# A change to a kernel

A Trainium2 kernel in raw Bass. Each change is traced through the code before it is run; then its result is given, and at the end why.

## The inputs

The reference program's inputs, by name, type and shape:

~~~text
x: float32 [2, 512, 128]
ctx_768: float32 [2, 154, 96]
L0_attn_w_attn: float32 [128, 384]
L0_attn_w_proj: float32 [128, 128]
L0_attn_lambda_q1: float32 [4]
L0_attn_lambda_q2: float32 [4]
L0_attn_lambda_k1: float32 [4]
L0_attn_lambda_k2: float32 [4]
L0_attn_gamma: float32 [8]
L0_xattn_Wq: float32 [128, 1024]
L0_xattn_Wk: float32 [96, 1024]
L0_xattn_Wv: float32 [96, 1024]
L0_xattn_Wo: float32 [1024, 128]
L0_xattn_bo: float32 [128]
L0_ffn_Wr: float32 [128, 8]
L0_ffn_br: float32 [8]
L0_ffn_Wi: float32 [8, 128, 512]
L0_ffn_bi: float32 [8, 512]
L0_ffn_Wg: float32 [8, 128, 512]
L0_ffn_bg: float32 [8, 512]
L0_ffn_Wo: float32 [8, 512, 128]
L0_ffn_bo: float32 [8, 128]
L0_ffn_gamma: float32 [8, 128]
L0_ffn_beta: float32 [8, 128]
~~~

## The kernel

This version passes the check below. Parts that the changes do not touch are left out, as marked.

~~~python
from contextlib import ExitStack
import numpy as np
import concourse.bass as bass
from concourse import mybir
F32 = mybir.dt.float32
F32R = mybir.dt.float32r
BF16 = mybir.dt.bfloat16
I32 = mybir.dt.int32
ALU = mybir.AluOpType
ACT = mybir.ActivationFunctionType
AX = mybir.AxisListType
P = 128
NB, TB, D = 2, 512, 128
T = NB * TB
QT, NT = TB // P, T // P
HD = 4
SH = D // HD
GH = 4
NG = SH // GH
STEPS = NB * NG
# ... lines 21 to 24 left out
HEAD_ROWS = HD * COMBOS
LAMBDA_INIT = 0.2
RMS_EPS, LN_EPS, EXPERT_EPS = 1e-5, 1e-5, 1e-12
XH, XD, KC, DE = 16, 64, 154, 96
XCOLS = XH * KC
XT = -(-XCOLS // P)
XPAD = XT * P
HPC = 3
XCH = -(-XH // HPC)
# ... lines 34 to 41 stand in the diff
EXP_PARTS = [[(j, j, 1, j * P) for j in range(QT)], [(0, 1, 3, 0), (2, 3, 1, 3 * P)], [(1, 2, 2, 0)]]
EXP_WIDTH = [TB, TB, TB // 2]
UNITS = 3 * GH
HEAD_COLS = sum(EXP_WIDTH)
VALUE_BLOCKS = sorted((j, t, k, TB * part + col) for part, blocks in enumerate(EXP_PARTS) for j, t, k, col in blocks)
VALUE_AT = [2, 3, 5, 6, 8, 9, 10]
# ... lines 48 to 53 stand in the diff
def decoder_layer(nc, A, out):
    ctx = ExitStack()
    with ctx:
        def sb(name, shape, dt=F32):
            return ctx.enter_context(nc.sbuf_tensor(name, shape, dt))
        def sem(name):
            return ctx.enter_context(nc.semaphore(name))
        def cut(region, start, *dims):
            n = int(np.prod(dims))
            v = region[:, start:start + n]
            if len(dims) == 1:
                return v
            names = "abcd"[:len(dims)]
            sizes = {a: d for a, d in zip(names, dims)}
            return v.rearrange(f"p ({' '.join(names)}) -> p {' '.join(names)}", **sizes)
        columns = sb("columns", [P, 2 * P + 2 * NE * FT + NE + 1])
        ident = cut(columns, 0, P)
# ... lines 71 to 80 left out
        identb = sb("identb", [P, P], BF16)
# ... lines 82 to 85 left out
        small = sb("small", [P, 6, NT * XH])
# ... lines 87 to 91 left out
        vblock = cut(early, 0, NB, XT, 130)
        w_raw1 = cut(early, 0, 2, F)
        xres = cut(early, 1024, 2, TB)
        weighted = cut(early, 2048, NT, D)
        acc = cut(early, 3072, NT, D)
        stacks = sb("stacks", [P, 4, 2, TB], BF16)
        indicator = stacks[0:32, :, :, :].rearrange("p a b c -> p (a b c)")[:, 0:XPAD]
        probs = sb("probs", [P, 10240])
# ... lines 100 to 106 stand in the diff
        res = [cut(probs, 8192 + 1024 * n, NT, D) for n in range(2)]
        v_now = sb("v_now", [P, 2, QT, 2, 32])
        v_all = sb("v_all", [P, STEPS, QT, 16])
        w_raw0 = v_all[:, :, :, :].rearrange("p a b c -> p (a b c)").rearrange("p (a b) -> p a b", a=2)
        x2_both = sb("x2_both", [P, 2 * T])
# ... lines 112 to 114 left out
        x2 = cut(x2_both, 0, NT, D)
        x2T = cut(x2_both, 1024, T)
        out_t = [sb(f"out_t{n}", [P, TB]) for n in range(2)]
        neg_max = sb("neg_max", [P, 2, GH, QT])
        neg_maxb = sb("neg_maxb", [P, 2, 2, GH, QT], BF16)
        max_rows = sb("max_rows", [32, 2, P], BF16)
        wqT = sb("wqT", [P, XH // 2, D])
        attn = wqT[:, :, :].rearrange("p a b -> p (a b)").rearrange("p (s i c) -> p s i c", s=STEPS, i=QT)
# ... lines 123 to 128 stand in the diff
        wk = wkv[0:DE, 0:XH * XD]
        wv = wkv[0:DE + 1, XH * XD:].rearrange("p (h d) -> p h d", h=XH)
        xattnT = wkv[:, 0:2048].rearrange("p (n k t) -> p n k t", n=2, k=XH // 2)
        wo = sb("wo", [P, XH // 2, D])
        x1 = sb("x1", [P, NT, D])
# ... lines 134 to 138 left out
        x1T = sb("x1T", [P, 2, T], F32R)
        x2Tr = sb("x2Tr", [P, 2, T], F32R)
# ... lines 141 to 143 left out
        wo_e = sb("wo_e", [P, 2, FT, D])
        rows_e = sb("rows_e", [P, 2, 2, D])
        bgh = sb("bgh", [P, NE, FT])
        gamma_beta = sb("gamma_beta", [2 * NE, D])
# ... lines 148 to 157 stand in the diff
            "rows_loaded0", "rows_loaded1", "written0", "written1", "loaded_x1", "loaded_tok", "loaded_wv",
            "loaded_x", "loaded_attn", "loaded_const", "loaded_cross", "loaded_gate", "loaded_rows",
            "ones_ready", "pads_ready", "qk_ready", "v_ready", "v_copied", "high_ready", "parts_ready", "written",
            "kt_ready", "kt_copied", "fold_ready", "fold_high", "fold_low",
            "max_ready", "max_taken", "neg_high", "neg_low", "rows_ready", "rows_copied",
# ... lines 163 to 178 left out
        def bodies(eng, body, first=2):
            for i in range(-2, first):
                body(i, i, 0)
            with eng.Fori(0, 3) as turn:
                for c in range(first, first + 4):
                    body(turn * 4 + c, c, turn)
            for i in range(first + 12, STEPS + 2):
                body(i, i, 0)
# ... lines 187 to 193 left out
        def _(sp):
            sp.dma_start(w_attn, A["w_attn"]).then_inc(S["loaded_x"], 16)
            sp.dma_start(xT[:, 0:TB], A["xT"][:, 0:TB]).then_inc(S["loaded_x"], 16)
            sp.dma_start(xT[:, TB:T], A["xT"][:, TB:T]).then_inc(S["loaded_x1"], 16)
            sp.wait_ge(S["pads_ready"], 6)
            sp.dma_start(ctx_pad[0:DE, :, P:P + KC], A["ctxT"]).then_inc(S["loaded_cross"], 16)
# ... lines 200 to 202 left out
            def write(b, o, first, step, n, source, done):
                sp.dma_start(rows[b, o][:, first:first + step * (n - 1) + 1:step, :],
                             source.unsqueeze(1).broadcast_to([P, n, TB])).then_inc(done, 16)
# ... lines 206 to 219 left out
            def load_alone(i, c):
                n = (c + 1) % 2
                for h in range(GH):
                    own = slice(HEAD_ROWS * h, HEAD_ROWS * (h + 1))
# ... lines 224 to 227 left out
            sp.dma_start(identb[:, :], A["identb"]).then_inc(S["loaded_const"], 16)
            sp.dma_start(maskb[:, :], A["maskb"]).then_inc(S["loaded_const"], 16)
            sp.dma_start(wqT[:, :, :], A["wqT"].rearrange("(a p) d -> p a d", p=P)).then_inc(S["loaded_cross"], 16)
            sp.wait_ge(S["written0"], writes + 16 * 2 * NB)
            def body(i, c, q):
                if isinstance(i, int) and i == -2:
                    load_stacks(i, c, 2)
                if isinstance(i, int) and i == -1:
                    write_parts(1)
                    sp.dma_start(wv[0:DE, :, 0:XD], A["wv"].rearrange("p (h d) -> p h d", h=XH)).then_inc(S["loaded_wv"], 16)
# ... lines 238 to 253 left out
            sp.wait_ge(S["st_ready"], UNITS * STEPS)
# ... lines 255 to 266 left out
            sp.wait_ge(S["v_staged"], QT * STEPS)
# ... lines 268 to 270 left out
            sp.wait_ge(S["xpv_ready"], NT * XOB)
# ... lines 272 to 278 left out
        def _(act):
# ... lines 280 to 286 left out
            for b in range(NB):
                act.wait_ge(S["v_ready"], b + 1)
                nc.scalar.copy(v_all[:, b * NG:(b + 1) * NG, :, :].rearrange("p g j d -> p j g d"),
                               bank[4 + b][:, :].rearrange("p (j g d) -> p j g d", j=QT, g=NG)).then_inc(S["v_copied"], 1)
            act.dma_start(x_tok[:, :, :], A["x"].rearrange("(n p) d -> p n d", p=P)).then_inc(S["loaded_tok"], 16)
            act.dma_start(wo[:, :, :], A["wo"].rearrange("(k p) d -> p k d", p=P)).then_inc(S["loaded_tok"], 16)
            act.dma_start(gamma_beta[:, :], A["gamma_beta"]).then_inc(S["loaded_tok"], 16)
            act.wait_ge(S["lam_in"], 1)
            nc.scalar.activation(lam[:, 2:4], lam[:, 0:2], ACT.Exp).then_inc(S["lam_exp"], 1)
            for n in range(XH // 2):
                act.wait_ge(S["kt_ready"], n + 1)
                nc.scalar.copy(kT[:, n, :], bank[6 + n % 2][:, 0:NB * KC]).then_inc(S["kt_copied"], 1)
            for n in range(NB * XCH):
                b, c = divmod(n, XCH)
                to, w = fold_heads(0, b, c)
# ... lines 302 to 307 stand in the diff
                    act.wait_ge(S["otr_done"], i - 3)
                nc.scalar.copy(out_t[c % 2][:, :], bank[6][:, :]).then_inc(S["ot_copied"], 1)
            def body(i, c, q):
                if has(i, i):
                    at_least(act, S["pv_done"], i, i - 1)
                    for u in range(UNITS):
                        act.wait_ge(S["st_ready"], UNITS * i + u + 1)
                        h, part = divmod(u, 3)
                        w = EXP_WIDTH[part]
                        nc.scalar.activation(pr[c % 2][:, h, TB * part:TB * part + w], bank[3 + part][:, 0:w],
# ... lines 318 to 366 stand in the diff
            act.wait_ge(S["loaded_attn"], 32)
            def activations(e, half):
                for f in range(FT):
# ... lines 370 to 382 left out
            nc.scalar.copy(coefT[0], bank[6][0:2 * NE, :]).then_inc(S["coefT_copied"], 1)
            nc.scalar.copy(coefT[1], bank[7][0:2 * NE, :]).then_inc(S["coefT_copied"], 1)
# ... lines 385 to 387 left out
        def _(pool):
# ... lines 389 to 398 left out
            def body(i, c, q):
# ... lines 400 to 402 left out
                for h in range(GH):
                    pool.wait_ge(S["exp_done"], UNITS * i + 3 * h + 1)
# ... lines 405 to 411 left out
            def split(e):
# ... lines 413 to 419 left out
                for m in range(2):
                    nc.gpsimd.tensor_tensor(w_split[n][:, 1, m, :], w_raw[n][:, m, :],
                                            w_split[n][:, 0, m, :].bitcast(F32), ALU.subtract).then_inc(S["split_done"], 1)
            def residual(e, half):
                n = 2 * e + half
                if half == 0:
                    pool.wait_ge(S[f"rows_loaded{e % 2}"], 16 * (e // 2 + 1))
                    nc.gpsimd.tensor_tensor(rows_e[:, e % 2, 1, :], rows_e[:, e % 2, 1, :], rows_e[:, e % 2, 1, :],
                                            ALU.add).then_inc(S["rows2_ready"], 1)
# ... lines 429 to 431 left out
                nc.gpsimd.tensor_tensor(xres[:, half, :].rearrange("p (n d) -> p n d", n=QT),
                                        x2d[:, half * QT:(half + 1) * QT, :],
                                        rows_e[:, e % 2, 1:2, :].broadcast_to([P, QT, D]),
                                        ALU.add).then_inc(S["xres_ready"], 1)
            def accumulate(e):
                pool.wait_ge(S["weighted_ready"], e + 1)
                for half in range(2):
                    own = slice(half * QT, (half + 1) * QT)
# ... lines 440 to 460 left out
        def _(dve):
            count = [0]
            def link(ins):
                count[0] += 1
                ins.then_inc(S["dve_step"], 1)
                dve.wait_ge(S["dve_step"], count[0])
            def rsqrt(y, v, tmp):
                link(nc.vector.tensor_scalar(tmp.bitcast(I32), v.bitcast(I32), 1, None, ALU.logical_shift_right))
                link(nc.vector.tensor_scalar(y.bitcast(I32), tmp.bitcast(I32), -1.0, float(0x5F3759DF),
                                             ALU.mult, ALU.add))
                for _ in range(3):
                    link(nc.vector.tensor_tensor(tmp, y, y, ALU.mult))
                    link(nc.vector.scalar_tensor_tensor(out=tmp, in0=tmp, scalar=-0.5, in1=v, op0=ALU.mult, op1=ALU.mult))
                    link(nc.vector.scalar_tensor_tensor(out=y, in0=tmp, scalar=1.5, in1=y, op0=ALU.add, op1=ALU.mult))
# ... lines 475 to 483 left out
            def layer_norm(dst, src, tiles):
                stats = small[:, 0, 0:6 * tiles].rearrange("p (n c) -> p n c", c=6)
                mv = small[:, 1, 0:2 * tiles].rearrange("p (n c) -> p n c", c=2)
                v, y, tmp = small[:, 2, 0:tiles], small[:, 3, 0:tiles], small[:, 4, 0:tiles]
# ... lines 488 to 495 left out
            for b in range(NB):
                for o in range(2):
                    own = slice(b * TB, (b + 1) * TB)
# ... lines 499 to 502 left out
                    nc.vector.tensor_copy(parts[:, o, 1, own], rest[:, o, :]).then_inc(S["parts_ready"], 1)
                    dve.wait_ge(S["parts_ready"], 2 * n + 1)
                    nc.vector.tensor_tensor(parts[:, o, 2, own], rest[:, o, :], parts[:, o, 1, own],
                                            ALU.subtract).then_inc(S["parts_ready"], 1)
# ... lines 507 to 510 left out
            nc.vector.tensor_reduce(lam[:, 0:2], small[:, 0, 0:8].rearrange("p (a d) -> p a d", a=2), AX.X,
                                    ALU.add).then_inc(S["lam_in"], 1)
# ... lines 513 to 517 left out
            for n in range(NB * XCH):
# ... lines 519 to 521 left out
                nc.vector.scalar_tensor_tensor(out=fold_heads(1, b, c)[0],
                                               in0=bank[6 + n % 2][:, 0:w * KC].rearrange("p (h s) -> p h s", h=w),
                                               scalar=0.125, in1=high.bitcast(F32), op0=ALU.mult,
                                               op1=ALU.subtract).then_inc(S["fold_low"], 1)
            nc.vector.memset(fold[:, :, :, XCOLS:XPAD].bitcast(F32), 0.0).then_inc(S["fold_low"], 1)
            def head_math(i, c, u):
                o = bank[7][:, :].rearrange("p (i g d) -> p i g d", i=QT, g=GH)
                val = head_val[:, c % 2, :, :, :]
                if u == 7:
                    dve.wait_ge(S["otr_done"], i - 1)
                    nc.vector.reciprocal(head_inv[:, :, :], o[:, :, :, 8]).then_inc(S["head_inv_done"], 1)
                if u == 8:
                    odd = head_inv[:, :, :].rearrange("p i (h two) -> p (i h) two", two=2)[:, :, 1:2]
                    dve.wait_ge(S["head_inv_done"], i - 1)
                    nc.vector.tensor_scalar(odd, odd, lam[:, 5:6], None, ALU.mult).then_inc(S["head_scaled"], 1)
                if u == 9:
                    dve.wait_ge(S["head_scaled"], i - 1)
                    nc.vector.tensor_tensor(val.rearrange("p i g d -> p (i g) d"),
                                            o[:, :, :, 0:8].rearrange("p i g d -> p (i g) d"),
                                            head_inv[:, :, :].rearrange("p i g -> p (i g)").unsqueeze(2)
                                            .broadcast_to([P, QT * GH, 8]), ALU.mult).then_inc(S["head_taken"], 1)
                if u == 10:
                    pair = val.rearrange("p i (h two) d -> p (i h) two d", two=2)
                    dve.wait_ge(S["head_taken"], i - 1)
                    nc.vector.tensor_tensor(
                        attn[:, bass.ds(i - 2, 1), :, :].rearrange("p s i (h d) -> p (s i h) d", h=2),
                        pair[:, :, 0, :], pair[:, :, 1, :], ALU.add).then_inc(S["head_done"], 1)
            def body(i, c, q):
# ... lines 550 to 552 left out
                for u in range(UNITS):
                    h, part = divmod(u, 3)
                    if has(i, i + 2):
                        dve.wait_ge(S["max_ready"], UNITS * (i + 2) + u + 1)
                        for qt, col in MAX_PARTS[part]:
                            ins = nc.vector.tensor_reduce(m[:, h, qt:qt + 1], bank[part][:, col:col + (qt + 1) * P],
                                                          AX.X, ALU.max, negate=True)
                        ins.then_inc(S["max_taken"], 1)
                    if u == 2 and has(i, i + 1):
                        dve.wait_ge(S["rows_ready"], i + 2)
                        if has(i, i - 1):
# ... lines 564 to 569 stand in the diff
                    dve.wait_ge(S["max_taken"], UNITS * (i + 3))
                    nc.vector.tensor_copy(neg_maxb[:, c % 2, 0, :, :], m).then_inc(S["neg_high"], 1)
# ... lines 572 to 643 stand in the diff
                                             x1[:, own, :], ALU.add))
                layer_norm(x2[:, own, :], x2[:, own, :], QT).then_inc(S["x2_ready"], 1)
                dve.wait_ge(S["x2T_high"], b + 1)
                nc.vector.tensor_tensor(x2Tr[:, 1, b * TB:(b + 1) * TB], bank[6 + b][:, :],
                                        x2Tr[:, 0, b * TB:(b + 1) * TB].bitcast(F32),
                                        ALU.subtract).then_inc(S["x2T_low"], 1)
            dve.wait_ge(S["xtr_ready"], 2 * NT)
            dve.wait_ge(S["x2_ready"], NB)
            nc.vector.tensor_scalar(x2d, x2, 2.0, None, ALU.mult).then_inc(S["applied"], 1)
            nc.vector.tensor_scalar(bgh[:, :, :], bg, 0.5, None, ALU.mult).then_inc(S["bgh_ready"], 1)
# ... lines 654 to 661 left out
            nc.vector.tensor_tensor(G[0], G[2], over(row[:, 0, :]), ALU.subtract).then_inc(S["gate_exp_in"], 1)
# ... lines 663 to 683 left out
            v, y, tmp = small[:, 2, 0:NT], small[:, 3, 0:NT], small[:, 4, 0:NT]
            def gated(e, half, f):
# ... lines 686 to 689 left out
                nc.vector.scalar_tensor_tensor(out=hidden[half][:, f, :], in0=gate[:, f, :], scalar=1.0,
                                               in1=gelu[:, f, :], op0=ALU.add, op1=ALU.mult).then_inc(S["hidden_done"], 1)
            def take(e, half):
                n = 2 * e + half
                own = slice(half * QT, (half + 1) * QT)
# ... lines 695 to 697 left out
                nc.vector.tensor_tensor(r[:, own, :], bank[4 + half][:, :].rearrange("p (n d) -> p n d", n=QT),
                                        xres[:, half, :].rearrange("p (n d) -> p n d", n=QT),
                                        ALU.add).then_inc(S["down_taken"], 1)
# ... lines 701 to 742 left out
            for half in range(2):
                own = slice(half * QT, (half + 1) * QT)
# ... lines 745 to 748 left out
        def _(pe):
# ... lines 750 to 763 left out
            for n in range(XH // 2):
                if n >= 2:
                    pe.wait_ge(S["kt_copied"], n - 1)
                nc.tensor.matmul(bank[6 + n % 2][:, 0:NB * KC], wk[:, n * P:(n + 1) * P],
                                 ctx_pad[0:DE, :, P:P + KC], start=True, stop=True).then_inc(S["kt_ready"], 1)
            pe.wait_ge(S["kt_copied"], XH // 2)
# ... lines 770 to 783 left out
            pe.wait_ge(S["fold_low"], NB * XCH)
            pe.wait_ge(S["pads_ready"], 8)
            def max_unit(i, c, q, u):
# ... lines 787 to 790 left out
                own = slice(HEAD_ROWS * h, HEAD_ROWS * (h + 1))
# ... lines 792 to 813 left out
            def value_block(i, c, n):
                j, t, k, col = VALUE_BLOCKS[n]
                p = (c - 1) % 2
                if n == 0:
                    pe.wait_ge(S["masked"], GH * i)
                    pe.wait_ge(S["exp_done"], UNITS * i)
# ... lines 820 to 828 left out
            def body(i, c, q):
                for u in range(UNITS):
                    if has(i, i + 2):
                        max_unit(i, c, q, u)
                    if u == 1 and has(i, i + 1):
                        pe.wait_ge(S["neg_low"], i + 2)
                        nc.tensor.transpose(bank[7][0:32, 0:64].bitcast(BF16),
                                            neg_maxb[:, (c + 1) % 2, :, :, :].rearrange("p a h i -> p (a h i)"),
                                            identb[:, :]).then_inc(S["rows_ready"], 1)
                    if has(i, i):
# ... lines 839 to 844 stand in the diff
                            pe.wait_ge(S["rows_copied"], i + 2)
                        else:
                            pe.wait_ge(S["head_taken"], i - 2)
                        for t in range(QT):
# ... lines 849 to 858 stand in the diff
                for m, k in enumerate(range(3 * g, min(3 * g + 3, XT))):
                    for s in range(2):
                        h = segments(k)[0] + s
                        at = max(P + k * P - KC * h, 0)
                        h = min(h, XH - 1)
                        ins = nc.tensor.matmul(to[:, 130 * m + 65 * s:130 * m + 65 * s + 65],
# ... lines 865 to 912 stand in the diff
                        pe.wait_ge(S["xtr_copied"], 2 * n - 1 + half)
                    if n == QT:
                        pe.wait_ge(S["x2T_low"], 1)
# ... lines 916 to 919 left out
            def cross_projection(n):
                pe.wait_ge(S["xtr_copied"], 2 * n + 2)
                to = bank[n // QT]
                for k in range(XH // 2):
# ... lines 924 to 940 stand in the diff
                    cols = slice(k * P, (k + 1) * P)
                    tok = slice(b * TB, (b + 1) * TB)
                    nc.tensor.matmul(to, fold[:, 0, b, cols], x1T[:, 0, tok], start=True, stop=False)
                    nc.tensor.matmul(to, fold[:, 0, b, cols], x1T[:, 1, tok], start=False, stop=False)
# ... lines 945 to 961 stand in the diff
                                pe.wait_ge(S["xnorm_done"], XOB * (n - 1) + c + 1)
                            at = 65 * (segments(k)[first] % HPO)
                            ins = nc.tensor.matmul(bank[3 + c][:, at:at + 65 * heads],
                                                   xprobs[:, k, t * P:(t + 1) * P],
                                                   vblock[:, b, k, 65 * first:65 * (first + heads)],
                                                   start=c not in started, stop=k == done[c], skip_group_check=True)
# ... lines 968 to 981 stand in the diff
                ins = nc.tensor.matmul(bank[5][:, n * NE:(n + 1) * NE], x2T[:, n * P:(n + 1) * P], wr,
                                       start=True, stop=True)
            ins.then_inc(S["logits_ready"], 1)
# ... lines 985 to 1070 left out
~~~

## The check

Each version is built for the chip and then run in the instruction-level simulator with its race detector on. The run must end, and the outputs must be finite and agree with the reference within bounds. A version can fail by a data race, a semaphore race, a deadlock, NaN or inf, wrong values, a read of memory that it has not written, or a refusal by the build. The simulator fills memory that was never written with NaN and refuses most reads of bytes that still belong to an earlier tile.

## Change 1, to the kernel above

~~~diff
--- before.py
+++ after.py
@@ -34,8 +34,14 @@
 FOLD_HEADS = [slice(2 * HPC * (c // 2) + c % 2, min(2 * HPC * (c // 2 + 1), XH), 2) for c in range(XCH)]
 HPO = 7
 XOB = -(-XH // HPO)
-SECOND_MAX = [[XCH * QT + m for m in range(1, XCH * QT) if m * XT // (XCH * QT) == k] for k in range(XT)]
-MAX_RING, SCORE_RING = [0, 1, 5], [2, 3, 4]
+MAX_RING, SCORE_RING = [[0, 1, 6], [1, 2]], [2, 3, 4]
+NORM_BANK = [2, 5]
+VALUE_MAX = [3, 6, 9, 12, 15, 18]
+TURN_AT, PROJ_AT, X1T_AT = 8, 10, 19
+X2T_AT = 14
+QT_CHUNKS = QT * XCH
+V_GROUPS = -(-XT // 3)
+V_AT = [{u: u - 1 for u in range(1, 8)}, {u: u + 3 for u in range(4, 11)}]
 NE, F = 8, 512
 FT = F // P
 MAX_PARTS = [[(3, 0)], [(2, 0), (0, 3 * P)], [(1, 0)]]
@@ -48,6 +54,7 @@
 def segments(k):
     return [h for h in range(XH) if h * KC < (k + 1) * P and (h + 1) * KC > k * P]
 OUTPUT_RUNS = []
+OUTPUT_LAST = [max(k for k in range(XT) if c in [h // HPO for h in segments(k)]) for c in range(XOB)]
 for _k in range(XT):
     _banks = [h // HPO for h in segments(_k)]
     OUTPUT_RUNS.append([(_banks.index(c), _banks.count(c), c) for c in sorted(set(_banks))])
@@ -100,7 +107,6 @@
         pr = [cut(probs, 5120 * n, GH, HEAD_COLS) for n in range(2)]
         zeros_b = cut(probs, 0, TB // 2).bitcast(BF16)
         xprobs = cut(probs, 0, XT, TB)
-        squares = cut(probs, 0, T)
         hidden = [cut(probs, 2048 * n, FT, TB) for n in range(2)]
         gelu = cut(probs, 4096, FT, TB)
         gate = cut(probs, 6144, FT, TB)
@@ -123,6 +129,7 @@
         kT = sb("kT", [P, XH // 2, NB * KC])
         xattn = kT[:, :, :].rearrange("p a b -> p (a b)")[:, 0:2048].rearrange("p (n c) -> p n c", n=2)
         x2d = kT[:, :, :].rearrange("p a b -> p (a b)")[:, 0:NT * D].rearrange("p (n d) -> p n d", n=NT)
+        turned = [kT[:, :, :].rearrange("p a b -> p (a b)")[:, T + TB * b:T + TB * (b + 1)] for b in range(NB)]
         attn_rms = kT[:, :, :].rearrange("p a b -> p (a b)")[:, 0:T].rearrange("p (n c) -> p n c", n=NT)
         ctx_pad = sb("ctx_pad", [DE + 1, NB, 2 * P + KC])
         wkv = sb("wkv", [P, XH * XD + XH * (XD + 1)])
@@ -148,10 +155,10 @@
         gatew = sb("gatew", [P, 8, NT, NE])
         coef = sb("coef", [P, NT, 2 * NE])
         coefT = [out_t[n][0:2 * NE, :] for n in range(2)]
-        xneg = sb("xneg", [P, 2, XH])
-        xnegb = sb("xnegb", [P, 2, 2, XH], BF16)
+        xneg = sb("xneg", [P, QT, XH])
+        xnegb = sb("xnegb", [P, QT, 2, XH], BF16)
         xneg_rows = sb("xneg_rows", [32, NB, TB], BF16)
-        xmax_free = sb("xrec", [P, 2, XH])
+        rec = small[:, 5, 0:2 * XH].rearrange("p (n h) -> p n h", n=2)
         bank = [ctx.enter_context(nc.psum_tensor(f"bank{n}", [P, TB], F32)) for n in range(8)]
         scratch = nc.dram_tensor("scratch", [NB * D * COMBOS, 2, TB], BF16, kind="Internal").ap()
         S = {n: sem(n) for n in ("zeroed", "head_inv_done", "head_scaled", "head_done", "consts_ready", "wo_loaded0", "wo_loaded1",
@@ -302,6 +309,25 @@
                 act.wait_ge(S["fold_ready"], n + 1)
                 nc.scalar.activation(to, bank[6 + n % 2][:, 0:w * KC].rearrange("p (h s) -> p h s", h=w), ACT.Copy,
                                      scale=0.125).then_inc(S["fold_high"], 1)
+            def copy_cross_v(n):
+                b, g = divmod(n, V_GROUPS)
+                w = min(3, XT - 3 * g)
+                act.wait_ge(S["vb_ready"], n + 1)
+                nc.scalar.copy(vblock[:, b, 3 * g:3 * g + w, :],
+                               bank[n % 2][:, 0:130 * w].rearrange("p (k c) -> p k c", k=w)).then_inc(S["vb_copied"], 1)
+            def copy_turned(b):
+                act.wait_ge(S["attnT_ready"], b + 1)
+                nc.scalar.copy(turned[b], bank[NORM_BANK[b]][:, :]).then_inc(S["attnT_copied"], 1)
+            def copy_x1T(b):
+                act.wait_ge(S["x1T_ready"], b + 1)
+                nc.scalar.copy(x1T[:, 0, b * TB:(b + 1) * TB], bank[NORM_BANK[b]][:, :]).then_inc(S["x1T_high"], 1)
+            def beside(i, u):
+                if isinstance(i, int) and i >= STEPS - 2:
+                    n = V_AT[i - STEPS + 2].get(u)
+                    if n is not None:
+                        copy_cross_v(n)
+                    if (i, u) == (STEPS - 1, 1):
+                        copy_turned(0)
             def take_out(i, c):
                 act.wait_ge(S["pv_done"], i - 1)
                 if not has(i, i):
@@ -318,49 +344,39 @@
                                              ACT.Exp).then_inc(S["exp_done"], 1)
                         if u == 1 and has(i, i - 2):
                             take_out(i, c)
+                        beside(i, u)
                 elif has(i, i - 2):
                     take_out(i, c)
             bodies(act, body)
-            for n in range(NB * 7):
-                b, g = divmod(n, 7)
-                w = min(3, XT - 3 * g)
-                act.wait_ge(S["vb_ready"], n + 1)
-                nc.scalar.copy(vblock[:, b, 3 * g:3 * g + w, :],
-                               bank[n % 2][:, 0:130 * w].rearrange("p (k c) -> p k c", k=w)).then_inc(S["vb_copied"], 1)
+            def copy_max_rows(b):
+                act.wait_ge(S["xrows_ready"], b + 1)
+                nc.scalar.copy(xneg_rows[:, b, :], bank[7][0:32, 0:TB // 2].bitcast(BF16)).then_inc(S["xrows_copied"], 1)
+            def copy_x2T(b):
+                act.wait_ge(S["x2T_ready"], b + 1)
+                nc.scalar.copy(x2T[:, b * TB:(b + 1) * TB], bank[6 + b][:, :]).then_inc(S["x2T_copied"], 1)
+                nc.scalar.copy(x2Tr[:, 0, b * TB:(b + 1) * TB], bank[6 + b][:, :]).then_inc(S["x2T_high"], 1)
+            copy_x1T(0)
             for b in range(NB):
-                act.wait_ge(S["attnT_ready"], b + 1)
-                nc.scalar.copy(out_t[b][:, :], bank[2 + b][:, :]).then_inc(S["attnT_copied"], 1)
-            for b in range(NB):
-                act.wait_ge(S["x1T_ready"], b + 1)
-                nc.scalar.copy(x1T[:, 0, b * TB:(b + 1) * TB], bank[6 + b][:, :]).then_inc(S["x1T_high"], 1)
-            def copy_max_rows(n):
-                act.wait_ge(S["xrows_ready"], n + 1)
-                nc.scalar.copy(xneg_rows[:, n // QT, (n % QT) * P:(n % QT + 1) * P],
-                               bank[6 + n % 2][0:32, 0:64].bitcast(BF16)).then_inc(S["xrows_copied"], 1)
-            for b in range(NB):
-                if b == 0:
-                    for n in range(QT):
-                        copy_max_rows(n)
+                copy_max_rows(b)
                 if b:
                     act.wait_ge(S["xpv_ready"], QT * XOB * b)
                 for k in range(XT):
                     act.wait_ge(S["xst_ready"], XT * b + k + 1)
                     nc.scalar.activation(xprobs[:, k, :], bank[SCORE_RING[(XT * b + k) % 3]][:, :],
                                          ACT.Exp).then_inc(S["xexp_done"], 1)
-                    for m in SECOND_MAX[k]:
-                        if b == 0 and m % XCH == 2 and m // XCH % QT:
-                            copy_max_rows(m // XCH - 1)
-                if b == 0:
-                    copy_max_rows(NT - 1)
+                    if b == 0 and k == TURN_AT:
+                        copy_turned(1)
+                    if b == 0 and k == X1T_AT:
+                        copy_x1T(1)
+                    if b == 1 and k == X2T_AT:
+                        copy_x2T(0)
                 for t in range(QT):
                     n = QT * b + t
                     for half in range(2):
                         act.wait_ge(S["xtr_ready"], 2 * n + half + 1)
                         nc.scalar.copy(xattnT[:, n % 2, 4 * half:4 * half + 4, :],
                                        bank[6 + half][:, :].rearrange("p (k t) -> p k t", k=4)).then_inc(S["xtr_copied"], 1)
-                act.wait_ge(S["x2T_ready"], b + 1)
-                nc.scalar.copy(x2T[:, b * TB:(b + 1) * TB], bank[6 + b][:, :]).then_inc(S["x2T_copied"], 1)
-                nc.scalar.copy(x2Tr[:, 0, b * TB:(b + 1) * TB], bank[6 + b][:, :]).then_inc(S["x2T_high"], 1)
+            copy_x2T(1)
             act.wait_ge(S["gate_exp_in"], 1)
             nc.scalar.activation(gatew[:, 1, :, :], gatew[:, 0, :, :], ACT.Exp).then_inc(S["gate_exp"], 1)
             act.wait_ge(S["bgh_ready"], 1)
@@ -564,6 +580,13 @@
                             dve.wait_ge(shift_loaded[(c - 1) % 4], 16 * SHIFT_ROWS * (turn_of(q, c, -1) + 1))
                         nc.vector.tensor_copy(max_rows[:, (c + 1) % 2, :],
                                               bank[7][0:32, 0:64].bitcast(BF16)).then_inc(S["rows_copied"], 1)
+                    if isinstance(i, int):
+                        if (i, u) == (STEPS - 2, 3):
+                            head_rms(0)
+                        if (i, u) == (STEPS - 1, 3):
+                            first_norm(0)
+                        if (i, u) == (STEPS, 11):
+                            low_part(0)
                     if has(i, i - 2):
                         head_math(i, c, u)
                 if has(i, i + 2):
@@ -572,72 +595,81 @@
                     dve.wait_ge(S["neg_high"], i + 3)
                     nc.vector.tensor_tensor(neg_maxb[:, c % 2, 1, :, :], m, neg_maxb[:, c % 2, 0, :, :],
                                             ALU.subtract).then_inc(S["neg_low"], 1)
-            bodies(dve, body)
-            dve.wait_ge(S["head_done"], STEPS)
-            heads = STEPS * QT * 2
-            ms, v, y, tmp = (small[:, n, 0:heads] for n in (1, 2, 3, 4))
-            flat = wqT[:, :, :].rearrange("p a b -> p (a b)")
-            link(nc.vector.tensor_tensor(squares, flat, flat, ALU.mult))
-            link(nc.vector.tensor_reduce(ms, squares.rearrange("p (n d) -> p n d", d=8), AX.X, ALU.add))
-            link(nc.vector.tensor_scalar(v, ms, 0.125, RMS_EPS, ALU.mult, ALU.add))
-            rsqrt(y, v, tmp)
-            roots = y.rearrange("p (s i h) -> p s i h", s=STEPS, i=QT)
-            for b in range(NB):
+            def head_rms(b):
+                dve.wait_ge(S["head_done"], NG * (b + 1))
+                heads = NG * QT * 2
+                own = slice(b * NG, (b + 1) * NG)
+                ms, v, y, tmp = (small[:, n, 0:heads] for n in (1, 2, 3, 4))
+                flat = wqT[:, :, :].rearrange("p a b -> p (a b)")[:, b * TB:(b + 1) * TB]
+                link(nc.vector.tensor_tensor(turned[b], flat, flat, ALU.mult))
+                link(nc.vector.tensor_reduce(ms, turned[b].rearrange("p (n d) -> p n d", d=8), AX.X, ALU.add))
+                link(nc.vector.tensor_scalar(v, ms, 0.125, RMS_EPS, ALU.mult, ALU.add))
+                rsqrt(y, v, tmp)
+                roots = y.rearrange("p (s i h) -> p s i h", s=NG, i=QT)
                 for t in range(QT):
                     ins = nc.vector.tensor_tensor(
                         attn_rms[:, b * QT + t, :].rearrange("p (g h d) -> p g h d", g=NG, h=2),
-                        attn[:, b * NG:(b + 1) * NG, t, :].rearrange("p g (h d) -> p g h d", h=2),
-                        roots[:, b * NG:(b + 1) * NG, t, :].unsqueeze(3).broadcast_to([P, NG, 2, 8]), ALU.mult)
+                        attn[:, own, t, :].rearrange("p g (h d) -> p g h d", h=2),
+                        roots[:, :, t, :].unsqueeze(3).broadcast_to([P, NG, 2, 8]), ALU.mult)
                 ins.then_inc(S["attn_ready"], 1)
-            dve.wait_ge(S["loaded_tok"], 48)
             def first_norm(b):
                 own = slice(b * QT, (b + 1) * QT)
+                if b == 0:
+                    dve.wait_ge(S["loaded_tok"], 48)
                 dve.wait_ge(S["proj_ready"], b + 1)
-                link(nc.vector.tensor_tensor(x1[:, own, :], bank[4 + b][:, :].rearrange("p (n d) -> p n d", n=QT),
+                link(nc.vector.tensor_tensor(x1[:, own, :], bank[NORM_BANK[b]][:, :].rearrange("p (n d) -> p n d", n=QT),
                                              x_tok[:, own, :], ALU.add))
                 layer_norm(x1[:, own, :], x1[:, own, :], QT).then_inc(S["x1_ready"], 1)
             def low_part(b):
                 dve.wait_ge(S["x1T_high"], b + 1)
-                nc.vector.tensor_tensor(x1T[:, 1, b * TB:(b + 1) * TB], bank[6 + b][:, :],
+                nc.vector.tensor_tensor(x1T[:, 1, b * TB:(b + 1) * TB], bank[NORM_BANK[b]][:, :],
                                         x1T[:, 0, b * TB:(b + 1) * TB].bitcast(F32),
                                         ALU.subtract).then_inc(S["x1T_low"], 1)
-            first_norm(0)
+            bodies(dve, body)
+            def take_maximum(m):
+                n, c = divmod(m, XCH)
+                t = n % QT
+                w = min(HPC, XH - HPC * c)
+                ring = MAX_RING[n // QT]
+                if m == QT * XCH:
+                    dve.wait_ge(S["xrows_ready"], 1)
+                dve.wait_ge(S["xmax_ready"], m + 1)
+                nc.vector.tensor_reduce(xneg[:, t, HPC * c:HPC * c + w],
+                                        bank[ring[m % QT_CHUNKS % len(ring)]][:, 0:w * KC].rearrange("p (h s) -> p h s", s=KC),
+                                        AX.X, ALU.max, negate=True).then_inc(S["xmax_taken"], 1)
+                if c == XCH - 1:
+                    dve.wait_ge(S["xmax_taken"], m + 1)
+                    link(nc.vector.tensor_copy(xnegb[:, t, 0, :], xneg[:, t, :]))
+                    nc.vector.tensor_tensor(xnegb[:, t, 1, :], xneg[:, t, :], xnegb[:, t, 0, :],
+                                            ALU.subtract).then_inc(S["xneg_done"], 1)
+            for m in range(QT_CHUNKS):
+                take_maximum(m)
+            head_rms(1)
             first_norm(1)
-            low_part(0)
-            low_part(1)
-            for n in range(NT):
-                if n >= 2:
-                    dve.wait_ge(S["xrows_ready"], n - 1)
-                for c in range(XCH):
-                    w = min(HPC, XH - HPC * c)
-                    m = XCH * n + c
-                    dve.wait_ge(S["xmax_ready"], m + 1)
-                    nc.vector.tensor_reduce(xneg[:, n % 2, HPC * c:HPC * c + w],
-                                            bank[MAX_RING[m % 3]][:, 0:w * KC].rearrange("p (h s) -> p h s", s=KC),
-                                            AX.X, ALU.max, negate=True).then_inc(S["xmax_taken"], 1)
-                dve.wait_ge(S["xmax_taken"], XCH * (n + 1))
-                link(nc.vector.tensor_copy(xnegb[:, n % 2, 0, :], xneg[:, n % 2, :]))
-                nc.vector.tensor_tensor(xnegb[:, n % 2, 1, :], xneg[:, n % 2, :], xnegb[:, n % 2, 0, :],
-                                        ALU.subtract).then_inc(S["xneg_done"], 1)
+            dve.wait_ge(S["x1T_ready"], NB)
             for t in range(NT):
                 ins = nc.vector.tensor_tensor(x1[:, t, :], x1[:, t, :], bo_bc, ALU.add)
             link(ins)
-            rec = xmax_free
+            low_part(1)
             for b in range(NB):
                 for t in range(QT):
                     n = QT * b + t
                     if n >= 2:
                         dve.wait_ge(S["xtr_ready"], 2 * (n - 1))
-                    for c in range(XOB):
-                        w = min(HPO, XH - HPO * c)
-                        own = slice(HPO * c, HPO * c + w)
-                        dve.wait_ge(S["xpv_ready"], XOB * n + c + 1)
-                        o = bank[3 + c][:, 0:65 * w].rearrange("p (h d) -> p h d", h=w)
-                        link(nc.vector.reciprocal(rec[:, n % 2, own], o[:, :, 64]))
-                        nc.vector.tensor_tensor(xattn[:, n % 2, :].rearrange("p (h d) -> p h d", h=XH)[:, own, :],
-                                                o[:, :, 0:64],
-                                                rec[:, n % 2, own].unsqueeze(2).broadcast_to([P, w, 64]),
-                                                ALU.mult).then_inc(S["xnorm_done"], 1)
+                    for k in range(XT):
+                        if k in OUTPUT_LAST:
+                            c = OUTPUT_LAST.index(k)
+                            w = min(HPO, XH - HPO * c)
+                            own = slice(HPO * c, HPO * c + w)
+                            dve.wait_ge(S["xpv_ready"], XOB * n + c + 1)
+                            o = bank[3 + c][:, 0:65 * w].rearrange("p (h d) -> p h d", h=w)
+                            link(nc.vector.reciprocal(rec[:, n % 2, own], o[:, :, 64]))
+                            nc.vector.tensor_tensor(xattn[:, n % 2, :].rearrange("p (h d) -> p h d", h=XH)[:, own, :],
+                                                    o[:, :, 0:64],
+                                                    rec[:, n % 2, own].unsqueeze(2).broadcast_to([P, w, 64]),
+                                                    ALU.mult).then_inc(S["xnorm_done"], 1)
+                        if b == 0 and k in VALUE_MAX:
+                            take_maximum(QT_CHUNKS + XCH * t + VALUE_MAX.index(k))
                 own = slice(b * QT, (b + 1) * QT)
                 dve.wait_ge(S["xproj_ready"], QT * (b + 1))
                 link(nc.vector.tensor_tensor(x2[:, own, :], bank[b][:, :].rearrange("p (n d) -> p n d", n=QT),
@@ -839,6 +871,7 @@
                         score_unit(i, c, q, u)
                     if has(i, i - 1) and u in VALUE_AT:
                         value_block(i, c, VALUE_AT.index(u))
+                    beside(i, u)
                     if u == 6 and has(i, i - 2):
                         pe.wait_ge(S["ot_copied"], i - 1)
                         if has(i, i + 1):
@@ -849,10 +882,11 @@
                             ins = nc.tensor.transpose(bank[7][:, t * P:(t + 1) * P], out_t[c % 2][:, t * P:(t + 1) * P],
                                                       ident)
                         ins.then_inc(S["otr_done"], 1)
-            bodies(pe, body)
-            pe.wait_ge(S["loaded_wv"], 16)
-            for n in range(NB * 7):
-                b, g = divmod(n, 7)
+            def cross_value_group(n):
+                b, g = divmod(n, V_GROUPS)
+                if n == 0:
+                    pe.wait_ge(S["loaded_wv"], 16)
+                    pe.wait_ge(S["max_taken"], UNITS * STEPS)
                 if n >= 2:
                     pe.wait_ge(S["vb_copied"], n - 1)
                 to = bank[n % 2]
@@ -865,48 +899,68 @@
                                                ctx_pad[:, b, at:at + P],
                                                wv[:, h, :], start=True, stop=True)
                 ins.then_inc(S["vb_ready"], 1)
-            for b in range(NB):
+            def turn_outputs(b):
                 pe.wait_ge(S["attn_ready"], b + 1)
+                if b:
+                    pe.wait_ge(S["exp_done"], UNITS * STEPS)
                 for t in range(QT):
-                    ins = nc.tensor.transpose(bank[2 + b][:, t * P:(t + 1) * P], attn_rms[:, b * QT + t, :], ident)
+                    ins = nc.tensor.transpose(bank[NORM_BANK[b]][:, t * P:(t + 1) * P], attn_rms[:, b * QT + t, :], ident)
                 ins.then_inc(S["attnT_ready"], 1)
+            def project(b):
                 pe.wait_ge(S["attnT_copied"], b + 1)
                 for t in range(QT):
-                    ins = nc.tensor.matmul(bank[4 + b][:, t * D:(t + 1) * D], out_t[b][:, t * P:(t + 1) * P],
+                    ins = nc.tensor.matmul(bank[NORM_BANK[b]][:, t * D:(t + 1) * D], turned[b][:, t * P:(t + 1) * P],
                                            scaled_proj[:, :], start=True, stop=True)
                 ins.then_inc(S["proj_ready"], 1)
-            for b in range(NB):
+            def turn_x1(b):
                 pe.wait_ge(S["x1_ready"], b + 1)
                 for t in range(QT):
-                    ins = nc.tensor.transpose(bank[6 + b][:, t * P:(t + 1) * P], x1[:, b * QT + t, :], ident)
+                    ins = nc.tensor.transpose(bank[NORM_BANK[b]][:, t * P:(t + 1) * P], x1[:, b * QT + t, :], ident)
                 ins.then_inc(S["x1T_ready"], 1)
-            pe.wait_ge(S["vb_copied"], NB * 7)
-            pe.wait_ge(S["x1T_high"], NB)
-            def max_tile_rows(n):
-                pe.wait_ge(S["xneg_done"], n + 1)
-                if n < 2:
-                    pe.wait_ge(S["x1T_low"], NB)
+            def beside(i, u):
+                if not isinstance(i, int):
+                    return
+                if i == STEPS - 1 and u == 1:
+                    turn_outputs(0)
+                if i == STEPS - 1 and u == 3:
+                    project(0)
+                if i in (STEPS - 2, STEPS - 1) and u in V_AT[i - STEPS + 2]:
+                    cross_value_group(V_AT[i - STEPS + 2][u])
+                if i == STEPS and u == UNITS - 1:
+                    turn_x1(0)
+            bodies(pe, body)
+            pe.wait_ge(S["vb_copied"], NB * V_GROUPS)
+            pe.wait_ge(S["x1T_high"], 1)
+            def max_rows_of(b):
+                pe.wait_ge(S["xneg_done"], QT * (b + 1))
+                if b == 0:
+                    pe.wait_ge(S["head_taken"], STEPS)
                 else:
-                    pe.wait_ge(S["xrows_copied"], n - 1)
-                nc.tensor.transpose(bank[6 + n % 2][0:32, 0:64].bitcast(BF16),
-                                    xnegb[:, n % 2, :, :].rearrange("p a h -> p (a h)"),
-                                    identb[:, :]).then_inc(S["xrows_ready"], 1)
+                    pe.wait_ge(S["xtr_copied"], 2 * QT)
+                for t in range(QT):
+                    ins = nc.tensor.transpose(bank[7][0:32, t * P // 2:(t + 1) * P // 2].bitcast(BF16),
+                                              xnegb[:, t, :, :].rearrange("p a h -> p (a h)"), identb[:, :])
+                ins.then_inc(S["xrows_ready"], 1)
             def max_chunk(m):
                 n, c = divmod(m, XCH)
                 w = min(HPC, XH - HPC * c) * KC
-                if m >= 3:
-                    pe.wait_ge(S["xmax_taken"], m - 2)
-                nc.tensor.matmul(bank[MAX_RING[m % 3]][:, 0:w], x1T[:, 0, n * P:(n + 1) * P],
+                ring = MAX_RING[n // QT]
+                if m % QT_CHUNKS >= len(ring):
+                    pe.wait_ge(S["xmax_taken"], m - len(ring) + 1)
+                elif m == QT_CHUNKS:
+                    pe.wait_ge(S["xmax_taken"], m)
+                elif m == 2:
+                    pe.wait_ge(S["ot_copied"], STEPS)
+                nc.tensor.matmul(bank[ring[m % QT_CHUNKS % len(ring)]][:, 0:w], x1T[:, 0, n * P:(n + 1) * P],
                                  fold[:, 0, n // QT, HPC * KC * c:HPC * KC * c + w],
                                  start=True, stop=True).then_inc(S["xmax_ready"], 1)
-                if c == 2 and n % QT:
-                    max_tile_rows(n - 1)
-            for m in range(QT * XCH):
+            for m in range(QT_CHUNKS):
                 max_chunk(m)
+            max_rows_of(0)
             pe.wait_ge(S["ind_loaded"], 16)
             def cross_transposes(n):
-                if n == 0:
-                    pe.wait_ge(S["xrows_copied"], NT)
+                if n % QT == 0:
+                    pe.wait_ge(S["xrows_copied"], n // QT + 1)
                 for half in range(2):
                     pe.wait_ge(S["xnorm_done"], XOB * (n + 1))
                     if n:
@@ -924,17 +978,21 @@
                     ins = nc.tensor.matmul(to[:, (n % QT) * D:(n % QT + 1) * D], xattnT[:, n % 2, k, :], wo[:, k, :],
                                            start=(k == 0), stop=(k == XH // 2 - 1))
                 ins.then_inc(S["xproj_ready"], 1)
+            def turn_x2(b):
+                pe.wait_ge(S["x2_ready"], b + 1)
+                for t in range(QT):
+                    ins = nc.tensor.transpose(bank[6 + b][:, t * P:(t + 1) * P], x2[:, QT * b + t, :], ident)
+                ins.then_inc(S["x2T_ready"], 1)
             for b in range(NB):
-                if b == 0:
-                    max_tile_rows(QT - 1)
-                    max_chunk(QT * XCH)
                 for k in range(XT):
                     m = XT * b + k
                     if k == 0:
-                        pe.wait_ge(S["xrows_copied"], QT * (b + 1))
+                        pe.wait_ge(S["xrows_copied"], b + 1)
                         pe.wait_ge(S["x1T_low"], b + 1)
                         if b:
                             pe.wait_ge(S["xnorm_done"], QT * XOB * b)
+                        else:
+                            pe.wait_ge(S["exp_done"], UNITS * STEPS)
                     if m >= 3:
                         pe.wait_ge(S["xexp_done"], m - 2)
                     to = bank[SCORE_RING[m % 3]][:, :]
@@ -945,17 +1003,20 @@
                     nc.tensor.matmul(to, fold[:, 1, b, cols], x1T[:, 0, tok], start=False, stop=False)
                     nc.tensor.matmul(to, indicator[:, cols], xneg_rows[:, b, :], start=False,
                                      stop=True).then_inc(S["xst_ready"], 1)
-                    if b == 0:
-                        for m in SECOND_MAX[k]:
-                            max_chunk(m)
+                    if b == 0 and k == TURN_AT:
+                        turn_outputs(1)
+                    if b == 0 and k == PROJ_AT:
+                        project(1)
+                    if b == 0 and k == X1T_AT:
+                        turn_x1(1)
+                    if b == 1 and k == X2T_AT:
+                        turn_x2(0)
                 if b == 0:
-                    max_tile_rows(NT - 1)
-                    pe.wait_ge(S["xmax_taken"], NT * XCH)
+                    pe.wait_ge(S["x1T_low"], NB)
                 pe.wait_ge(S["xexp_done"], XT * (b + 1))
                 for t in range(QT):
                     n = QT * b + t
-                    started, done = [], [max(k for k in range(XT) for h in segments(k) if h // HPO == c)
-                                         for c in range(XOB)]
+                    started, done = [], OUTPUT_LAST
                     for k in range(XT):
                         for first, heads, c in OUTPUT_RUNS[k]:
                             if c not in started and n:
@@ -968,14 +1029,15 @@
                             started.append(c)
                             if k == done[c]:
                                 ins.then_inc(S["xpv_ready"], 1)
+                        if b == 0 and k in VALUE_MAX:
+                            max_chunk(QT_CHUNKS + XCH * t + VALUE_MAX.index(k))
                     if t:
                         cross_projection(n - 1)
                     cross_transposes(n)
                 cross_projection(QT * b + QT - 1)
-                pe.wait_ge(S["x2_ready"], b + 1)
-                for t in range(QT):
-                    ins = nc.tensor.transpose(bank[6 + b][:, t * P:(t + 1) * P], x2[:, QT * b + t, :], ident)
-                ins.then_inc(S["x2T_ready"], 1)
+                if b == 0:
+                    max_rows_of(1)
+            turn_x2(1)
             pe.wait_ge(S["x2T_copied"], NB)
             pe.wait_ge(S["xnorm_done"], NT * XOB)
             for n in range(NT):
~~~

### Trace

1. Hunks in order, with XT=20, XCH=6, XOB=3, QT=4, NT=8, STEPS=16, UNITS=12.
 - Constants: `MAX_RING` becomes [[0,1,6],[1,2]]; `NORM_BANK`=[2,5]; `VALUE_MAX`, `TURN_AT`=8, `PROJ_AT`=10, `X1T_AT`=19, `X2T_AT`=14, `V_GROUPS`=7, `V_AT`; `OUTPUT_LAST`.
 - Buffers: `squares` goes; `turned[b]` lies in kT columns 1024+512b; `xneg`/`xnegb` hold four tiles; `rec` moves into `small[:, 5]`.
 - ACT: cross-value copies and `copy_turned(0)` move into steps 14 and 15; row copies become one per half; `copy_turned(1)`, `copy_x1T(1)`, `copy_x2T(0)` go between exps.
 - DVE: `head_rms(0)`, `first_norm(0)`, `low_part(0)` enter the main loop; `take_maximum` for the second half goes between normalisations.
 - PE: `beside` calls, per-half turns, max chunks inside the value loop, `max_rows_of`, `turn_x2`.

2. Constants by hand. Head 6 ends at column 1078, head 13 at 2156, head 15 at 2464, so `OUTPUT_LAST` is [8,16,19], equal to the old `done`. `V_AT` gives groups 0..6 at u=1..7 of step 14 and 7..13 at u=4..10 of step 15. `bodies` runs the Fori over 2..13, so 14..17 are Python ints and the `isinstance` tests fire.

3. Are banks 0, 1 and 2 free at step 14? `max_unit` runs only under `has(i, i + 2)`, last at i=13. Group 0 does `pe.wait_ge(S["max_taken"], UNITS * STEPS)`, 192, which DVE reaches at i=13. `turn_outputs(0)` at (15,1) on bank 2 follows it on PE. Closed.

4. Does the PE/ACT interleave deadlock at step 14? PE (14,1) issues its score unit, then group 0; ACT (14,1) does its exp, `take_out`, then waits `vb_ready` 1. PE group 2 at u=3 waits `vb_copied` 1, supplied at ACT u=1. Scores use three banks, and ACT's exp u-3 comes before anything needing PE u. No cycle.

5. The step-15 chain. PE (15,1) waits `attn_ready` 1 from DVE (14,3). There `head_rms(0)` waits `head_done` 8; DVE had done steps 0..11 by i=13, so 12. ACT (15,1) copies bank 2 to `turned[0]`; PE (15,3) waits `attnT_copied` 1 and projects into bank 2; DVE (15,3) waits `proj_ready` 1. Does PE before that need a later DVE step? PE (14,6) needs `rows_copied` 16 from DVE (14,2). PE (15,6) needs `head_taken` 13, reached at DVE (14,9). Closed.

6. `turn_x1(0)` at PE (16,11) needs `x1_ready` 1 from DVE (15,3); bank 2 was read by then. ACT's `copy_x1T(0)` comes after its i=17 `take_out`, which needs `pv_done` 16 from PE i=16 and `otr_done` 14 from PE i=15. DVE (16,11) `low_part(0)` waits `x1T_high` 1; its `head_taken` for step 14, which PE (17,6) needs as 15, was issued at (16,9). No cycle.

7. Operands of `head_rms`: attn is 16·4·16=1024 wide, so half b is columns 512b; 512/8=64=`heads`; `roots` is 8·4·2. `turned[b]` as square scratch is written and read by linked DVE work; ACT overwrites it only after `attnT_ready`, which follows `attn_ready`. kT has 8·308=2464 columns, so 2048 fits. kT's old readers were fold matmuls, ended before the main loop through `fold_low`. xattn later covers `attn_rms` and `turned`; DVE has by then waited `proj_ready` 2. Closed.

8. vblock in `early` is now written during steps 14 and 15. Could `early` hold something live then? Its other overlays are left out. The printed ones (w_raw1, xres, weighted, acc) are later users. The early DMA writes that feed the score rows begin no later than i=-1. Nothing printed conflicts.

9. First max pass: m=0,1 on banks 0,1 follow `vb_copied` 14; m=2 waits `ot_copied` 16 for bank 6; m≥3 waits `xmax_taken` m-2. x1T half 0 is ready through `x1T_high` 1. DVE takes 24. `max_rows_of(0)` waits `xneg_done` 4 and `head_taken` 16, which frees bank 7. Four bf16 transposes land at fp32 columns 64t, 128 bf16 each, word-aligned with an even count. The Trainium skill says each element then lands at its own address. ACT copies 32×512 bf16 into `xneg_rows[:, b, :]`. All bytes copied are written.

10. Scores of half 0: banks 2,3,4 wait `x1T_low` 1 (bank 2) and `exp_done` 192. At k=8 `turn_outputs(1)` uses bank 5, outside the score ring, after `exp_done`. DVE reaches `head_rms(1)` after its 24 maxima without needing PE past them. ACT copies after exp 8, PE projects at k=10, DVE norms, PE turns x1 at k=19 and ACT copies after exp 19. DVE waits `x1T_ready` 2 before adding `bo_bc` to x1, so both transposes have read x1. `low_part(1)` reads bank 5, and PE waits `x1T_low` 2 before value outputs reach bank 5. Closed.

11. Second max pass: m=24 waits `xmax_taken` 24; m=25 on bank 2 follows `xexp_done` 20; m=26 at k=9 waits 25. DVE's order per tile is maxima at k=3,6, output 0 at 8, 9,12,15, output 1 at 16, 18, output 2 at 19, matching PE. Tile n=2 begins with `xtr_ready` 2, made after PE's tile 0. The last m is 24+18+5=47. xnegb rewriting waits `xrows_ready` 1. Bank 0's projection starts at t=1, after `xmax_taken` 24; bank 6's transposes likewise.

12. Is interleaving with open accumulations safe? Values accumulate in banks 3..5 and chunks go to banks 1 and 2. The Trainium skill's PSUM page confines a clear to one bank, so no partial sum loses its bits.

13. Half boundary: `max_rows_of(1)` waits `xneg_done` 8 and `xtr_copied` 8; ACT made those copies before `copy_max_rows(1)`. Half 1 scores wait `xrows_copied` 2 and `xnorm_done` 12; max banks 1 and 2 are drained. `turn_x2(0)` at k=14 writes bank 6 after `xtr_copied` 8; DVE sets `x2_ready` before waiting `x2T_high`, given by ACT after exp 14. `cross_transposes(4)` waits `x2T_low` 1 for bank 6 and `xrows_copied` 2 for bank 7. `turn_x2(1)` follows `xtr_copied` 16. No overlap and no cycle.

14. `rec` in `small[:, 5, 0:32]`: only DVE uses it in printed lines, and the reciprocal is linked before its read. Printed norm scratch is rows 0..4; lines 488-495 are left out. Growth is 128 B for xneg and 128 B for xnegb, less 128 B for xrec.

15. Removed waits: `dve.wait_ge(S["loaded_tok"], 48)` survives in `first_norm(0)`, `loaded_wv` in group 0, and the old `x1T_high` 2 is covered by `x1T_low` 2. Semaphores whose meaning changed (`xrows_ready`, `xrows_copied`) have consistent totals of 2 at every printed wait.

16. No fault was met. The riskiest access is `turn_outputs(0)`/`project(0)` on bank 2 inside the main loop, closed by `pe.wait_ge(S["max_taken"], UNITS * STEPS)` and `attnT_copied`. The remaining doubt is what else lies in `early` while vblock is written at step 14. The forecast is a pass.

Verdict before the run: it passes the check (chance of passing: 83 in 100).

### Result

The version passed the check.

## Why change 1 passed

A near version deadlocked:

~~~text
DeadlockException: Deadlock detected!
simulate(): machine quiescent with 61 timeline(s) still parked — deadlock:
  core 0 I-1556: parked on SemWait { wait: SyncWait { sync_type: semaphore, id: 166, ant_name: Some("xst_ready"), wait_mode: sem_ge_imm, wait_value: Some(40), wait_reg: None }, receive_overhead_ns: 8 }
  core 0 I-2520: parked on SemWait { wait: SyncWait { sync_type: semaphore, id: 161, ant_name: Some("xmax_ready"), wait_mode: sem_ge_imm, wait_value: Some(31), wait_reg: None }, receive_overhead_ns: 7 }
[cut]
~~~

From that version to this one:

~~~diff
--- before.py
+++ after.py
@@ -55,6 +55,5 @@
     return [h for h in range(XH) if h * KC < (k + 1) * P and (h + 1) * KC > k * P]
 OUTPUT_RUNS = []
-OUTPUT_LAST = [max(k for k in range(XT) for h in range(XH) if h // HPO == c and h * KC < (k + 1) * P)
-               for c in range(XOB)]
+OUTPUT_LAST = [max(k for k in range(XT) if c in [h // HPO for h in segments(k)]) for c in range(XOB)]
 for _k in range(XT):
     _banks = [h // HPO for h in segments(_k)]
~~~

The easiest place to break is the normalisation, now tied to block index: DVE handles an output bank under `if k in OUTPUT_LAST`, and PE increments `xpv_ready` only at `k == done[c]`. So `OUTPUT_LAST` must name the last block each bank really gets. `if c in [h // HPO for h in segments(k)]` does: [8, 16, 19].

The near line lacked the head-end test. Any started head met `h * KC < (k + 1) * P` at k=19, giving [19, 19, 19]. By the code, `OUTPUT_LAST.index(19)` is then 0, so DVE makes one `xnorm_done` increment per tile. PE increments `xpv_ready` once, for bank index 2, the only one in the runs at k=19. DVE's wait for `xpv_ready` 1 passes, but `cross_transposes(0)` needs `xnorm_done` 3 and has 1. PE stops after chunks 24..29; DVE enters tile 1 and `take_maximum(30)` waits for `xmax_ready` 31, the value in the message (I-2520, likely this wait). `xst_ready` 40 is the last score of half 1, which PE never issues; which engine owns I-1556 is not shown.

The rule comes from the code: each tile needs three `xpv_ready` and three `xnorm_done` increments, in the same block order on PE and DVE.

On a chip. No chip run of this version is shown, and a pass in the simulator leaves that open.

The trace in hindsight. The forecast was right. Step 2 decided it by computing [8,16,19] "equal to the old `done`", and step 11 put DVE's maxima and outputs in PE's order. Step 16 named bank 2 as riskiest; the near run points instead at the list of last blocks, which steps 2 and 11 had closed. Step 8 rested on left-out overlays of `early` and on a guess about when the early DMA writes begin; step 14 rested partly on left-out norm lines, step 4 on the unprinted score unit and step 7 on unprinted readers of `kT`. The pass settles these doubts for the simulator only.

To carry over. When a consumer's work is moved into a producer's block loop, compute the list of last blocks by hand and check that each bank gets its own distinct index, since `index(k)` on repeated values silently drops the rest.
